# A change to a kernel

A Trainium2 kernel in raw Bass. Each change is traced through the code before it is run; then its result is given, and at the end why.

## The inputs

From the reference program:

~~~python
kernel_name = 'mk_vit_tower_d1_tok_img256_r4_ca8fe8'
~~~

The reference program's inputs, by name, type and shape:

~~~text
x: float32 [16, 1, 224, 224]
L0_tok_W: float32 [64, 64]
L0_tok_b: float32 [64]
L0_attn_Wk: float32 [64, 64]
L0_attn_Wq: float32 [64, 64]
L0_attn_Wv: float32 [64, 64]
L0_attn_Wlr: float32 [64, 1]
L0_attn_blr: float32 [1]
L0_attn_Ws: float32 [2, 64, 64]
L0_attn_bs: float32 [2, 64]
L0_ffn_ln1_w: float32 [64]
L0_ffn_ln2_w: float32 [64]
L0_ffn_wq: float32 [64, 64]
L0_ffn_wk: float32 [32, 64]
L0_ffn_wv: float32 [32, 64]
L0_ffn_wo: float32 [64, 64]
L0_ffn_router_w: float32 [8, 64]
L0_ffn_w1: float32 [8, 170, 64]
L0_ffn_w2: float32 [8, 64, 170]
L0_ffn_w3: float32 [8, 170, 64]
~~~

## The kernel

This version passes the check below. Parts that the changes do not touch are left out, as marked.

~~~python
from contextlib import ExitStack
import numpy as np
import concourse.bass as bass
from concourse import mybir
F32 = mybir.dt.float32
F32R = mybir.dt.float32r
BF16 = mybir.dt.bfloat16
ALU = mybir.AluOpType
ACT = mybir.ActivationFunctionType
AX = mybir.AxisListType
IMAGES = 16
SIDE = 28
TOK = SIDE * SIDE
TP = 112
NT = TOK // TP
D = 64
PATCH = 8
NH, NKV, HD = 4, 2, 16
QK = (NH + NKV) * HD
# ... lines 20 to 30 left out
Q_ROWS = 96
# ... lines 32 to 37 left out
C_FOLD = C_DEN + 128
C_LOW64 = C_FOLD + 64
C_LOW32 = C_LOW64 + 1
C_MAXROW = C_LOW32 + 1
C_RANK = C_MAXROW + NH
C_HALF = C_RANK + NT * NE
C_ALL = C_HALF + NT
def shape_constants():
# ... lines 46 to 48 left out
    for out in range(3):
        for r in range(128):
            part, d = (r % 64) // 16, r % 16
            src = (out * 2 + r // 64) * HD + d
# ... lines 53 to 59 left out
    for r in range(128):
        c[32 * (r // 32) + HD, C_DEN + r // 32] = 1
    c[:, C_FOLD:C_FOLD + 64] = np.concatenate([np.eye(64), np.eye(64)])
    c[64:, C_LOW64] = -1
    c[32:64, C_LOW32] = -1
    for h in range(NH):
# ... lines 66 to 68 left out
    inv = 1.0 / 10000.0 ** (np.arange(0, HD, 2, dtype=np.float32) / HD)
    freqs = np.outer(np.arange(TOK, dtype=np.float32), inv)
    emb = np.concatenate([freqs, freqs], -1)
    sign = np.where(np.arange(HD) < HD // 2, -1, 1).astype(np.float32)
    cos = np.tile(np.cos(emb).T, (NH + NKV, 1))
    sin = np.tile((np.sin(emb) * sign).T, (NH + NKV, 1))
# ... lines 75 to 81 left out
class Steps:
    def __init__(self, eng, sem):
        self.eng, self.sem, self.start, self.n, self.base = eng, sem, 0, 0, 0
    def round(self, i, per):
        self.n, self.base = 0, self.start + i * per
    def link(self, ins):
        self.n += 1
        ins.then_inc(self.sem, 1)
        self.eng.wait_ge(self.sem, self.base + self.n)
def vit_block(nc, A):
    ctx = ExitStack()
    with ctx:
# ... lines 94 to 98 left out
        rope = sb("rope", [QK, 2, TOK])
        sel = sb("sel", [128, 6, 128], F32R)
# ... lines 101 to 112 left out
        NA = 2 * QK + NKV * HD
# ... lines 114 to 124 left out
        wo = sb("wo", [128, D])
        hx_store = nc.dram_tensor("hx_store", (TP, IMAGES, 2 * NT * D), F32, kind="Internal").ap()
        gacc = sb("gacc", [D + 1, 2, D])
        gtmp = sb("gtmp", [D + 1, 2, D])
        pv = sb("pv", [128, TOK])
        patch = pv[0:D + 1, :]
# ... lines 131 to 144 left out
        h2_held, x2_held = sb("h2_held", [TP, NT, D]), sb("x2_held", [TP, NT, D])
        rest = sb("rest", [TP, NT, D])
        sq2 = sb("sq2", [TP, NT, D])
        st2 = sb("st2", [TP, 8, NT])
        xd2 = sb("xd2", [TP, NT, 2, D])
        xd = sb("xd", [TP, NT, 2, D])
        xh = sb("xh", [128, TOK], F32R)
        xs = sb("xs", [128, TOK], F32R)
        xm = sb("xm", [128, TOK], F32R)
        xmh = sb("xmh", [128, TOK], F32R)
        qk = sb("qk", [QK, TOK])
        qkh = sb("qkh", [QK, TOK], F32R)
        qkl = sb("qkl", [QK, TOK], F32R)
        qx = sb("qx", [Q_ROWS, NH, TOK], F32R)
        kx = sb("kx", [Q_ROWS, NKV, TOK], F32R)
        v1 = sb("v1", [TP, NT, NKV, 32])
        mx = sb("mx", [TP, NT, 32])
        pt = sb("pt", [128, 2, NH, TOK])
        mraw = pt[:].rearrange("p a h n -> p (a h n)")[:, 0:2 * PAIRS * PAIR_W]
        rden = sb("rden", [TP, NT, NH])
        ke2 = sb("ke2", [TP, NT, D + 2])
        yn = sb("yn", [128, TOK])
        qk_sin = yn[0:QK, :]
        rt = sb("rt", [TP, 8, NT, NE])
        wt = sb("wt", [TP, NT, 40])
        wth = xmh[0:40, :]
# ... lines 171 to 181 left out
        for s in range(2):
            hid = [hh[0:TP, k // 3, k % 3, :].rearrange("p (t f) -> p t f", f=D) for k in range(6)]
            IM.append(Image(
                patch=(patch, yn[0:D + 1, :])[s], hx_row=(hx_row, hx_b)[s],
                h=(h_in, hx_b[:, 0:NT * D].rearrange("p (t f) -> p t f", f=D))[s],
                x1=(x1, hx_b[:, NT * D:].rearrange("p (t f) -> p t f", f=D))[s],
                xt=(xt[:], cols(xd))[s], at=(at[:], cols(xd2))[s],
# ... lines 189 to 191 left out
                dz=(dz[:], rows(su, 1))[s], dz1=(dz1[:], rows(bw, 0))[s], st=(st, st2)[s], bank=4 * s))
        P = ctx.enter_context(nc.psum_tensor("P", [128, 8, BANK], F32))
        flat = P[:, :, :].rearrange("p b n -> p (b n)")
        def tiles(b):
            return P[0:TP, b, 0:NT * D].rearrange("p (t f) -> p t f", f=D)
        def tok_cols(c):
            t0, t1 = CHUNKS[c]
            return slice(t0 * TP, t1 * TP)
# ... lines 200 to 208 stand in the diff
                next(stages[which], None)
# ... lines 210 to 244 stand in the diff
            sig1 keys_saved alr_ready si1_ready slope1_ready a1_ready values_read z2_ps sig2 si2_ready
            slope2_ready dz2_ready da_ps dz1_ready grad_ps dve_steps grads_summed pool_steps""".split()
        S1 = [{n: sem(f"{n}_{s}") for n in in_first} for s in range(2)]
        def first_pass(eng, image):
# ... lines 249 to 255 stand in the diff
                             (wk_t[:], A["wk_t"]), (wq_t[:], A["wq_t"]), (w1l_t[:], A["w1l_t"]), (ws[:], A["ws"]),
                             (wproj[:, 64:193], A["wproj"]), (wqproj[:, D:], A["wqp"]),
                             (araw[0:64, :], A["attnw"]), (araw[64:128, :], A["attnw"]),
# ... lines 259 to 261 left out
                             (w2[:], A["w2"]), (wo[:], A["wo"])):
                sp.dma_start(dst, src).then_inc(S["loaded"], 16)
            with sp.Fori(0, IMAGES // 2) as r:
# ... lines 265 to 272 left out
            for s in range(2):
                sp.wait_ge(S1[s]["hx_stored"], 16 * (IMAGES // 2) + 16)
# ... lines 275 to 279 left out
            def result_out(i):
                sp.wait_ge(S["out_ready"], i + 2)
# ... lines 282 to 284 left out
            with sp.Fori(0, IMAGES - 3) as i:
                result_out(i)
                hx_in(i + 3)
            for i in range(IMAGES - 3, IMAGES):
                result_out(i)
            sp.wait_ge(S["out_sent"], 16 * IMAGES + 16)
        N_LOADS = 19
        @block.gpsimd
        def _(pool):
            setting = Steps(pool, S["pool_set"])
            settings = [(v1[:], 0.0), (mx[:], 0.0), (wt[:], 0.0), (gacc[:], 0.0),
                        (kx[64:96, :, :].bitcast(F32), 1.0), (wproj[:, 193:194], 0.0),
                        (v1[:, :, :, HD:HD + 1], 1.0)]
# ... lines 298 to 305 left out
            def image(r, s):
# ... lines 307 to 310 left out
                for layer, (given, out, done) in enumerate((("si1_ready", m.sp1, "slope1_ready"),
# ... lines 312 to 314 left out
                    nc.gpsimd.tensor_tensor(out, m.si, m.sg, ALU.mult).then_inc(S["pool_steps"], 1)
                    nc.gpsimd.tensor_tensor(m.sq, m.si, m.sg, ALU.add).then_inc(S["pool_steps"], 1)
# ... lines 317 to 324 left out
            def memory(i):
# ... lines 326 to 330 left out
            def prepare(i):
                pool.wait_ge(S["xd_ps"], 2 * i + 1)
                pool.sem_inc(S["waited"], 1)
                nc.gpsimd.memset(qx[64:96, :, :].bitcast(F32), 0.0).then_inc(S["qx_zero"], 1)
                pool.wait_ge(S["qx_zero"], i + 1)
                yield
            def maxima(i):
                yield
            def scores(i):
                for n, (kb, q0, q1) in enumerate(PIECES):
                    if q0 == kb * TP:
                        for hp in range(2):
                            pool.wait_ge(S["exp_done"], i * 22 + 2 * n + hp + 1)
                            pool.sem_inc(S["waited"], 1)
                            d = pt[0:TP, kb % 2, 2 * hp:2 * hp + 2, kb * TP:(kb + 1) * TP]
                            nc.gpsimd.affine_select(out=d, in_=d, compare_op=ALU.is_ge, fill=0.0, base=0,
                                                    pattern=[[0, 2], [1, TP]], channel_multiplier=-1
# ... lines 348 to 361 stand in the diff
                        if p == 0:
                            pool.sem_inc(S["waited"], 1)
                            ins = nc.gpsimd.tensor_copy(zacc[:, cols], zz[:, g % 2, 0:w])
                        else:
                            ins = nc.gpsimd.tensor_tensor(zacc[:, cols], zacc[:, cols], zz[:, g % 2, 0:w], ALU.add)
                        ins.then_inc(S["z_added"], 1)
                        pool.wait_ge(S["z_added"], 8 * j + g + 1)
                    yield
            second_pass(pool, memory, prepare, maxima, scores, after, experts)
        @block.tensor
        def _(pe):
            mm = nc.tensor.matmul
            def transposes(src, rows, b, ready):
                pe.sem_inc(S["waited"], 1)
                for c, (t0, t1) in enumerate(CHUNKS):
                    for t in range(t0, t1):
                        last = nc.tensor.transpose(P[0:rows, b + c, (t - t0) * TP:(t - t0 + 1) * TP],
                                                   src(t), ident[0:TP, 0:TP])
                    last.then_inc(ready, 1)
            pe.wait_ge(S["loaded"], 16 * N_LOADS)
            pe.wait_ge(S["set_done"], 1)
            mm(P[0:D, 0, 0:D], wk_t[:], ws[0:D, 0, :], start=True, stop=True).then_inc(S["wz0_ps"], 1)
            pe.wait_ge(S["wproj_ready"], 1)
            def tiled(b, lhs, rhs, ready):
                for t in range(NT):
                    last = mm(P[0:TP, b, t * D:(t + 1) * D], lhs(t), rhs, start=True, stop=True)
                last.then_inc(ready, 1)
            def image(r, s):
# ... lines 390 to 394 left out
                tiled(b, lambda t: m.patch[:, tile(t)], tokw[:], S["h_ps"])
# ... lines 396 to 400 left out
                for t in range(NT):
                    o = b * BANK + t * 256
                    last = mm(flat[0:TP, o:o + 194], m.xt[:, tile(t)], wproj[:], start=True, stop=True)
# ... lines 404 to 409 left out
                tiled(b + 2, lambda t: m.at[:, tile(t)], ws[:, 1, :], S["z2_ps"])
# ... lines 411 to 413 left out
                for t in range(NT):
                    mm(P[0:D + 1, b + 3, 256 + D:256 + 2 * D], m.a1[:, t, 0:D + 1], m.dz[:, t, :],
# ... lines 416 to 418 left out
                tiled(b + 2, lambda t: m.xt[0:D, tile(t)], w1l_t[:], S["da_ps"])
# ... lines 420 to 422 left out
                for t in range(NT):
                    last = mm(P[0:D + 1, b + 3, 256:256 + D], m.ke[:, t, 0:D + 1], m.dz1[:, t, :],
# ... lines 425 to 429 left out
            mm(P[0:D, 0, 0:D], wq_t[:], nws[0:D, 0, :], start=True, stop=True).then_inc(S["wz_ps"], 1)
# ... lines 431 to 433 left out
            def turned(src):
                return lambda t: src[:, t, :, :].rearrange("p a f -> p (a f)")
            def memory(i):
# ... lines 437 to 440 left out
                for t in range(NT):
                    last = mm(flat[0:TP, 4 * BANK + t * 128:4 * BANK + t * 128 + 128], xt[:, t * TP:(t + 1) * TP],
# ... lines 443 to 449 left out
                tiled(4, lambda t: at[:, t * TP:(t + 1) * TP], nws[:, 1, :], S["pre_ps"])
                yield
                pe.wait_ge(S["z2_used"], i + 1)
# ... lines 453 to 492 stand in the diff
                        o = (n % 2) * BANK if qt < 4 else 0
                        if n >= 2:
                            pe.wait_ge(S["smax_read"], 28 * i + n - (1 if qt < 4 else 0))
                        keys = (qt + 1) * TP
                        for k0 in range(0, keys, BANK):
                            k1 = min(keys, k0 + BANK)
                            diag = max(k0, qt * TP)
                            mm(flat[0:TP, o + k0:o + k1], qx[:, h, qt * TP:keys], kx[:, h // 2, k0:k1],
                               start=True, stop=diag >= k1)
                            if diag < k1:
# ... lines 503 to 509 stand in the diff
                    for t in range(t0, t1):
                        last = mm(P[64:96, c, (t - t0) * TP:(t - t0 + 1) * TP], mx[:, t, :], ident[0:TP, 0:TP],
                                  start=True, stop=True)
# ... lines 513 to 515 left out
                def weights(n):
                    kb, q0, q1 = PIECES[n]
                    for hp in range(2):
# ... lines 519 to 521 left out
                        for j in range(2):
                            last = mm(P[0:TP, (m % 2) * 2 + j, 0:q1 - q0], kx[:, hp, kb * TP:(kb + 1) * TP],
                                      qx[:, 2 * hp + j, q0:q1], start=True, stop=True)
                        last.then_inc(S["st_ps"], 1)
                def values(n):
# ... lines 527 to 530 left out
                    c = q0 >= 448
                    for h in range(NH):
                        last = mm(P[32 * h:32 * h + 32, 6 + c, q0 - 448 * c:q1 - 448 * c], v1[:, kb, h // 2, :],
                                  pt[0:TP, kb % 2, h, q0:q1], start=(kb == 0), stop=(kb == (6 if c else 3)))
                    last.then_inc(S["pv_ps"], 1)
                weights(0)
                pe.wait_ge(S["out_ready"], i + 1)
                yield
                for n in range(1, len(PIECES) + 1):
                    if n < len(PIECES):
                        weights(n)
                    values(n - 1)
                    yield
# ... lines 544 to 564 stand in the diff
                    c, p, k = n // 12, n // 3 % 4, n % 3
                    m = TAIL_W if k == 2 else MAIN
                    for b, ready, freed in ((2, "h1_ps", "silu_done"), (4, "h3_ps", "hh_ready")):
# ... lines 568 to 570 left out
                        for w in (wmh, wml):
                            last = mm(P[0:m, b + n % 2, 0:width(c)], w[:, o:o + m], xm[:, tok_cols(c)],
                                      start=(w is wmh), stop=(w is wml))
                        last.then_inc(S[ready], 1)
                def down(g):
                    c, p = g // 4, g % 4
                    w = width(c)
                    if g >= 1:
                        pe.wait_ge(S["bw_saved"], 8 * j + g)
                    mm(P[:, 7, 0:w], selp[:, p, :], wts[:, tok_cols(c)], start=True,
# ... lines 581 to 584 left out
                    for e in range(2):
                        mm(P[64 * e:64 * e + 64, 6, 0:w], w2[:, 3 * p + e, :], hh[:, g % 2, e, 0:w], start=True,
                           stop=False)
                    for e in range(2):
# ... lines 589 to 608 stand in the diff
                pe.wait_ge(S["z_added"], 8 * j + 8)
                for t in range(NT):
                    last = mm(P[0:TP, 6, t * D:(t + 1) * D], zacc[:, t * TP:(t + 1) * TP],
# ... lines 612 to 614 left out
            second_pass(pe, memory, prepare, maxima, scores, after, experts)
        @block.scalar
        def _(act):
            copy = lambda out, in_: nc.scalar.activation(out, in_, ACT.Copy)
            def evacuate(dst, rows, b, ps, ready, i, per, n):
                for c in range(2):
                    act.wait_ge(S[ps], i * per + n + c)
                    copy(dst[0:rows, tok_cols(c)], P[0:rows, b + c, 0:width(c)]).then_inc(S[ready], 1)
            act.wait_ge(S["set_done"], 1)
            def image(r, s):
                m, S = IM[s], S1[s]
                b = m.bank
                def evacuate(dst, n):
                    for c in range(2):
                        act.wait_ge(S["xt_ps"], 6 * r + n + c)
                        copy(dst[0:D, tok_cols(c)], P[0:D, b + c, 0:width(c)]).then_inc(S["xt_ready"], 1)
                act.wait_ge(S["h_ps"], r + 1)
                act.wait_ge(S["hx_stored"], 16 * r + 16)
                copy(m.h, tiles(b)).then_inc(S["h_saved"], 1)
                yield
                evacuate(m.xt, 1)
# ... lines 636 to 642 left out
                evacuate(m.at, 3)
# ... lines 644 to 646 left out
                nc.scalar.activation(m.sg, tiles(b + 2), ACT.Sigmoid).then_inc(S["sig2"], 1)
                yield
                evacuate(m.xt, 5)
                yield
            first_pass(act, image)
            def memory(i):
                evacuate(xt, D, 4, "pre_ps", "ar_ready", i, 6, 1)
# ... lines 654 to 656 left out
                nc.scalar.activation(sg[:], zq[:, :, 0:D], ACT.Tanh, scale=0.5).then_inc(S["tanh_z"], 1)
                yield
                evacuate(at, D, 4, "pre_ps", "ar_ready", i, 6, 4)
                yield
                act.wait_ge(S["pre_ps"], 6 * i + 6)
                nc.scalar.activation(sg[:], tiles(4), ACT.Tanh, scale=0.5).then_inc(S["tanh_z2"], 1)
                yield
# ... lines 664 to 682 stand in the diff
                act.wait_ge(S["mxt_ps"], 2 * i + 1)
                for h in range(NH):
                    nc.scalar.activation(qx[64:96, h, tok_cols(0)], P[64:96, 0, 0:width(0)], ACT.Copy,
                                         scale=con[64:96, C_MAXROW + h:C_MAXROW + h + 1]
                                         ).then_inc(S["mrow_act"], 1)
                for n, (kb, q0, q1) in enumerate(PIECES):
                    if kb >= 2:
                        act.wait_ge(S["pv_ps"], 11 * i + first_piece(kb - 1))
                    for hp in range(2):
                        m = 2 * n + hp
                        act.wait_ge(S["st_ps"], 22 * i + m + 1)
                        b = (m % 2) * 2
                        nc.scalar.activation(pt[0:TP, kb % 2, 2 * hp:2 * hp + 2, q0:q1],
# ... lines 696 to 714 stand in the diff
                        act.wait_ge(S["h1_ps"], 24 * j + n + 1)
                        if n >= 2:
# ... lines 717 to 725 stand in the diff
                        if g >= 2:
                            act.wait_ge(S["z_ready"], 8 * j + g - 1)
                        copy(bw[:, g % 2, 0:w], P[:, 7, 0:w]).then_inc(S["bw_saved"], 1)
                    yield
            second_pass(act, memory, prepare, maxima, scores, after, experts)
        @block.vector
        def _(dve):
# ... lines 733 to 737 left out
            def mean_rstd(src, centre, var, rstd, n, link, st=st, sq=sq[:], xc=xc[:]):
                if centre:
                    link(V.reduce_sum(st[:, 0, :], src, axis=AX.X))
                    link(V.tensor_scalar(st[:, 1, :], st[:, 0, :], 1.0 / D, None, ALU.mult))
                    link(V.tensor_tensor(xc, src, over_tiles(st[:, 1, :]), ALU.subtract))
                    src = xc
                link(V.tensor_tensor(sq, src, src, ALU.mult))
                link(V.reduce_sum(st[:, 5, :], sq, axis=AX.X))
                V.tensor_scalar(st[:, 2, :], st[:, 5, :], 1.0 / D, EPS_LN if centre else EPS_RMS, ALU.mult,
                                ALU.add).then_inc(var, 1)
# ... lines 748 to 750 left out
            V.tensor_copy(sel[:], con[:, C_SELH:C_SELH + 768].rearrange("p (o r) -> p o r", o=6))
# ... lines 752 to 754 left out
            for raw, hi, lo, ln in ((araw, wah, wal, 0), (rraw, wrh, wrl, 1), (mraw, wmh, wml, 1)):
                link(V.tensor_scalar(raw[:], raw[:], lnw[:, ln:ln + 1], None, ALU.mult))
# ... lines 757 to 767 left out
            dve.sem_inc(S["out_ready"], 1)
            chains = [Steps(dve, S1[s]["dve_steps"]) for s in range(2)]
            def image(r, s):
                m, S = IM[s], S1[s]
                chains[s].round(r, D1)
# ... lines 773 to 776 left out
                V.tensor_tensor(m.x1, m.xc, over_tiles(m.st[:, 3, :]), ALU.mult).then_inc(S["x1_ready"], 1)
# ... lines 778 to 781 left out
                V.tensor_tensor(m.si, pr[:, :, 0:D], m.sg, ALU.mult).then_inc(S["si1_ready"], 1)
                dve.wait_ge(S["si1_ready"], r + 1)
                V.tensor_tensor(m.a1[:, :, 0:D], m.ke[:, :, 0:D], m.si, ALU.add).then_inc(S["a1_ready"], 1)
# ... lines 785 to 787 left out
                link(V.tensor_scalar(m.st[:, 6, :], m.st[:, 4, :], MAX_ALR * 2.0 / D, None, ALU.mult))
# ... lines 789 to 791 left out
                V.tensor_tensor(m.si, tiles(b + 2), m.sg, ALU.mult).then_inc(S["si2_ready"], 1)
                dve.wait_ge(S["si2_ready"], r + 1)
                link(V.tensor_tensor(m.xc, m.xc, m.si, ALU.add))
                link(V.tensor_tensor(m.dp, m.xc, over_tiles(m.st[:, 6, :]), ALU.mult))
                dve.wait_ge(S["slope2_ready"], r + 1)
                V.tensor_tensor(m.dz, m.dp, m.sp2, ALU.mult).then_inc(S["dz2_ready"], 1)
# ... lines 798 to 800 left out
                link(V.tensor_tensor(m.xc, tiles(b + 2), m.dp, ALU.add))
                V.tensor_tensor(m.dz1, m.xc, m.sp1, ALU.mult).then_inc(S["dz1_ready"], 1)
                yield
                dve.wait_ge(S["grad_ps"], r + 1)
                V.tensor_tensor(gacc[:], gacc[:], P[0:D + 1, b + 3, 256:256 + 2 * D].rearrange(
                    "p (l n) -> p l n", l=2), ALU.add).then_inc(S["grads_summed"], 1)
                dve.wait_ge(S["grads_summed"], r + 2)
                assert chains[s].n == D1, chains[s].n
                yield
            first_pass(dve, image)
            link(V.tensor_scalar(gtmp[:], gacc[:], -1.0, None, ALU.mult))
            link(V.tensor_tensor(gtmp[:], gacc[:], gtmp[:], ALU.max))
            link(V.tensor_scalar(gtmp[:], gtmp[:], EPS_ADAM, None, ALU.add))
            link(V.reciprocal(gtmp[:], gtmp[:]))
            link(V.tensor_tensor(gtmp[:], gacc[:], gtmp[:], ALU.mult))
            link(V.tensor_scalar(gtmp[:], gtmp[:], LR, None, ALU.mult))
            link(V.tensor_scalar(nws[:], ws[:], 1.0 - LR * WD, None, ALU.mult))
# ... lines 818 to 823 left out
            def normed(src, i, link, stats, squares, var, rstd, count, dup, ready):
                mean_rstd(src, False, S[var], S[rstd], count, link, stats, squares)
                V.tensor_tensor(dup[:], src.unsqueeze(2).broadcast_to([TP, NT, 2, D]),
                                stats[:, 3, :].unsqueeze(2).unsqueeze(3).broadcast_to([TP, NT, 2, D]),
                                ALU.mult).then_inc(S[ready], 1)
            def low_parts(dst, high, low, b, given, ready, i):
                r = dst.shape[0]
                for c in range(2):
                    dve.wait_ge(S[given], 2 * i + c + 1)
                    V.scalar_tensor_tensor(dst[:, tok_cols(c)], high[:, tok_cols(c)].bitcast(F32),
                                           con[0:r, low:low + 1], P[0:r, b + c, 0:width(c)], ALU.mult,
                                           ALU.add).then_inc(S[ready], 1)
            pre = Steps(dve, S["pre_steps"])
            post = Steps(dve, S["post_steps"])
            route = Steps(dve, S["route_steps"])
            def memory(i):
                pre.round(i, D_MEMORY)
                yield
                zq = flat[0:TP, 4 * BANK:4 * BANK + NT * 128].rearrange("p (t f) -> p t f", f=128)
                dve.wait_ge(S["tanh_z"], i + 1)
                pre.link(V.scalar_tensor_tensor(sq[:], sg[:], 1.0, zq[:, :, 0:D], ALU.add, ALU.mult))
                V.scalar_tensor_tensor(a1[:, :, 0:D], sq[:], 0.5, zq[:, :, D:], ALU.mult,
                                       ALU.add).then_inc(S["a1_used"], 1)
                dve.wait_ge(S["a1_used"], i + 1)
                pre.link(V.tensor_tensor(h2[:], a1[:, :, 0:D], h_in, ALU.add))
# ... lines 849 to 851 left out
                dve.wait_ge(S["tanh_z2"], i + 1)
                V.scalar_tensor_tensor(sq[:], sg[:], 1.0, tiles(4), ALU.add, ALU.mult).then_inc(S["z2_used"], 1)
                dve.wait_ge(S["z2_used"], i + 1)
                pre.link(V.scalar_tensor_tensor(h2[:], sq[:], 0.5, h2[:], ALU.mult, ALU.add))
                yield
                mean_rstd(h2[:], True, S["var_pre"], S["rstd_pre"], 2 * i + 1, pre.link)
                pre.link(V.tensor_tensor(x2[:], xc[:], over_tiles(st[:, 3, :]), ALU.mult))
                normed(x2[:], i, pre.link, st, sq[:], "var_pre", "rstd_pre", 2 * i + 2, xd, "xd_ready")
                assert pre.n == D_MEMORY, pre.n
                yield
            def prepare(i):
                low_parts(xs, xh, C_LOW64, 0, "xh_ready", "xs_ready", i)
# ... lines 864 to 883 stand in the diff
                        n = qt * NH + h
                        dve.wait_ge(S["smax_ps"], 28 * i + n + 1)
# ... lines 886 to 892 stand in the diff
                dve.wait_ge(S["held"], i + 1)
                dve.wait_ge(S["mxt_ps"], 2 * i + 2)
                for h in range(NH):
                    V.tensor_scalar(qx[64:96, h, tok_cols(1)], P[64:96, 1, 0:width(1)],
                                    con[64:96, C_MAXROW + h:C_MAXROW + h + 1], None,
                                    ALU.mult).then_inc(S["mrow_dve"], 1)
                yield
            rank = con[0:TP, C_RANK:C_RANK + NT * NE].rearrange("p (t e) -> p t e", e=NE)
            def after(i):
# ... lines 902 to 924 stand in the diff
                dve.wait_ge(S["logit_ps"], i + 1)
                lg = P[0:TP, 7, 0:NT * NE].rearrange("p (t e) -> p t e", e=NE)
                link(V.reduce_max(st2[:, 0, :], lg, axis=AX.X))
                V.tensor_tensor(rs(0), lg, over_tiles(st2[:, 0, :], NE), ALU.subtract).then_inc(S["logit_read"], 1)
                yield
                dve.wait_ge(S["exp_r"], i + 1)
# ... lines 931 to 936 stand in the diff
                    link(V.tensor_tensor(rs(3), src, over_tiles(st2[:, 4 + k, :], NE), ALU.is_equal))
                    link(V.tensor_tensor(rs(3), rs(3), rank, ALU.mult))
                    link(V.reduce_max(st2[:, 6, :], rs(3), axis=AX.X))
                    link(V.tensor_tensor(rs(4 + k), rank, over_tiles(st2[:, 6, :], NE), ALU.is_equal))
                    if k == 0:
                        link(V.scalar_tensor_tensor(rs(2), rs(4), -2.0, rs(1), ALU.mult, ALU.add))
                        src = rs(2)
                    yield
                link(V.tensor_tensor(rs(5), rs(5), rs(4), ALU.add))
                link(V.tensor_tensor(rs(1), rs(1), rs(5), ALU.mult))
                link(V.reduce_sum(st2[:, 6, :], rs(1), axis=AX.X))
                link(V.tensor_scalar(st2[:, 6, :], st2[:, 6, :], EPS_TOP, None, ALU.add))
                link(V.reciprocal(st2[:, 6, :], st2[:, 6, :]))
                link(V.tensor_tensor(wt[:, :, 0:NE], rs(1), over_tiles(st2[:, 6, :], NE), ALU.mult))
                V.tensor_copy(wt[:, :, 32:40], wt[:, :, 0:NE]).then_inc(S["wt_ready"], 1)
                yield
                low_parts(wts, wth, C_LOW32, 6, "wth_ready", "wts_ready", i)
# ... lines 954 to 962 stand in the diff
                        g = n // 3
                        dve.wait_ge(S["silu_done"], 24 * j + n + 1)
                        dve.wait_ge(S["h3_ps"], 24 * j + n + 1)
                        if g >= 2:
                            dve.wait_ge(S["y_ps"], 8 * j + g - 1)
# ... lines 968 to 975 stand in the diff
                        if g >= 2:
                            dve.wait_ge(S["z_added"], 8 * j + g - 1)
                        V.tensor_tensor(zz[:, g % 2, 0:w], bw[:, g % 2, 0:w], P[:, 6, 0:w],
                                        ALU.mult).then_inc(S["z_ready"], 1)
                    yield
                dve.wait_ge(S["fold_ps"], j + 1)
# ... lines 982 to 988 stand in the diff
    return next(n for n, p in enumerate(PIECES) if p[0] == kb)
def lay_out(x, L0_tok_W, L0_tok_b, L0_attn_Wk, L0_attn_Wq, L0_attn_Wv, L0_attn_Wlr, L0_attn_blr, L0_attn_Ws,
# ... lines 991 to 993 left out
    patches = x.reshape(IMAGES, n, PATCH, n, PATCH).transpose(2, 4, 0, 1, 3).reshape(D, IMAGES * TOK)
# ... lines 995 to 999 left out
    half = HD // 2
    swap = (np.arange(QK) // HD) * HD + (np.arange(QK) % HD + half) % HD
# ... lines 1002 to 1015 left out
    wo = zero(128, D)
    for h in range(NH):
        wo[32 * h:32 * h + HD] = L0_ffn_wo[:, h * HD:(h + 1) * HD].T
    con, rope = shape_constants()
    out = {
        "con": con, "rope": rope, "patches": patches,
# ... lines 1022 to 1026 left out
        "w13": w13, "w2": w2, "wo": wo,
    }
    return {k: np.ascontiguousarray(v) for k, v in out.items()}
def kernel(**inputs):
# ... lines 1031 to 1035 left out
    out = nc.dram_tensor("out_tokens", (IMAGES * TOK, D), F32, kind="ExternalOutput").ap()
# ... lines 1037 to 1039 left out
    return r.results[0]["out_tokens"].reshape(IMAGES, TOK, D)
~~~

## The check

Each version is built for the chip and then run in the instruction-level simulator with its race detector on. The run must end, and the outputs must be finite and agree with the reference within bounds. A version can fail by a data race, a semaphore race, a deadlock, NaN or inf, wrong values, a read of memory that it has not written, or a refusal by the build. The simulator fills memory that was never written with NaN and refuses most reads of bytes that still belong to an earlier tile.

## Change 1, to the kernel above

~~~diff
--- before.py
+++ after.py
@@ -200,9 +200,11 @@
         def width(c):
             return (CHUNKS[c][1] - CHUNKS[c][0]) * TP
         def spread_rows(copy, o, c):
-            dst, first, b = kx if o == 2 else qx, 0 if o == 2 else 2 * o, (2 * o + c) % 4
+            dst, first, b = kx if o == 2 else qx, 0 if o == 2 else 2 * o, c
             copy(dst[0:64, first, tok_cols(c)], P[0:64, b, 0:width(c)])
             return copy(dst[0:64, first + 1, tok_cols(c)], P[64:128, b, 0:width(c)])
+        def is_image(i, which):
+            return isinstance(i, int) and i == which
         def in_turn(*stages):
             order, stages = stages[0], list(stages[1:])
             for which in order:
@@ -210,35 +212,34 @@
             for stage in stages:
                 for _ in stage:
                     pass
-        def second_pass(eng, memory, prepare, maxima, scores, after, experts):
-            experts_and_maxima = [0, 1] * 28
-            scores_and_memory = [0, 0, 1] * 6
-            after_and_prepare = [0, 1] * 4
+        def second_pass(eng, memory, prepare, maxima, scores, after, experts, sum_up=lambda i: None):
+            scores_and_memory = [0, 1, 0, 1, 0, 0, 1, 0, 0, 1, 0, 1]
+            experts_and_rest = [0, 1, 0, 1, 0, 2, 0, 1, 0, 2, 0, 1, 2, 0, 2, 0, 1, 2, 0, 2, 0, 2] + [0, 3] * 20
             def round_(i, first=False, last=False):
                 if first:
                     in_turn([], memory(i))
                     in_turn([], prepare(i))
                     in_turn([], maxima(i))
-                else:
-                    in_turn(experts_and_maxima, experts(i - 1), maxima(i))
+                before = iter(()) if first else experts(i - 1)
                 if last:
                     in_turn([], scores(i))
-                    in_turn([], after(i))
-                    in_turn([], experts(i))
+                    in_turn(experts_and_rest, before, after(i), iter(()), iter(()))
                 else:
                     in_turn(scores_and_memory, scores(i), memory(i + 1))
-                    in_turn(after_and_prepare, after(i), prepare(i + 1))
+                    in_turn(experts_and_rest, before, after(i), prepare(i + 1), maxima(i + 1))
+                sum_up(i)
             round_(0, first=True)
             with eng.Fori(1, IMAGES - 1) as i:
                 round_(i)
             round_(IMAGES - 1, last=True)
+            in_turn([], experts(IMAGES - 1))
         names = """loaded set_done weights_split wz0_ps wproj_ready dve_steps
             nws_ready wz_ps wqproj_ready hx_back hx_free pre_ps ar_ready a1_used
             xd_ready xd_ps xh_ready xs_ready qk_ps v_saved rope_done qkh_ready qkl_ready spread_ps qx_zero
             smax_ps smax_read mxt_ps mrow_act mrow_dve st_ps exp_done diag_done pv_ps pv_saved den_ps
             yn_ready rden_ready rdent_ps wo_ps logit_ps logit_read exp_r wt_ready wt_ps wth_ready wts_ready bw_ps
             bw_saved h1_ps h3_ps hh_ready y_ps z_ready z_added fold_ps out_ready out_sent
-            pool_set waited tanh_z tanh_z2 rope_read rows_act rows_dve held post_steps pre_steps route_steps z2_used rest_ready
+            pool_set waited tanh_z tanh_z2 rope_read rows_act rows_dve held post_steps pre_steps route_steps z2_used wo_used rest_ready
             rstd_post rstd_pre silu_done var_post var_pre xd2_ps xd2_ready xm_ready xmh_ready""".split()
         S = {n: sem(n) for n in names}
         in_first = """patch_in patch_used h_ps h_saved var_ready rstd_ready x1_ready hx_stored xt_ps xt_ready proj_ps
@@ -249,7 +250,7 @@
             with eng.Fori(0, IMAGES // 2) as r:
                 in_turn([0, 1] * 9, image(r, 0), image(r, 1))
         block = ctx.enter_context(nc.Block())
-        D1, D_MEMORY, D_AFTER, D_ROUTER = 9, 11, 4, 21
+        D1, D_MEMORY, D_AFTER, D_ROUTER = 9, 11, 3, 21
         @block.sync
         def _(sp):
             for dst, src in ((con[:], A["con"]), (rope[:], A["rope"]), (tokw[:], A["tokw"]),
@@ -348,14 +349,16 @@
                                                     ).then_inc(S["diag_done"], 1)
                     yield
             def after(i):
-                yield
-                yield
+                for k in range(3):
+                    yield
                 rstd(st2, "var_post", "rstd_post", i + 1)
                 yield
             def experts(j):
-                for n in range(27):
-                    if n % 3 == 2 and n > 2:
-                        g = n // 3 - 1
+                yield
+                yield
+                for n in range(28):
+                    if n % 3 == 0 and n > 3:
+                        g = n // 3 - 2
                         c, p = g // PAIRS, g % PAIRS
                         w, cols = width(c), tok_cols(c)
                         pool.wait_ge(S["z_ready"], 8 * j + g + 1)
@@ -453,40 +456,43 @@
                 yield
             def prepare(i):
                 pe.wait_ge(S["xd_ready"], i + 1)
+                if not is_image(i, 0):
+                    pe.wait_ge(S["yn_ready"], 2 * i)
                 transposes(turned(xd), 128, 0, S["xd_ps"])
                 yield
                 pe.wait_ge(S["xs_ready"], 2 * i + 2)
+                if not is_image(i, 0):
+                    pe.wait_ge(S["wo_used"], i)
                 for c in range(2):
+                    if c == 1:
+                        pe.wait_ge(S["rope_read"], 2 * i + 1)
                     for k in range(2):
                         for w in (wah, wal):
-                            last = mm(P[0:QK, 2 - 2 * c + k, 0:width(c)], w[:, k * QK:(k + 1) * QK],
+                            last = mm(P[0:QK, k, 0:width(c)], w[:, k * QK:(k + 1) * QK],
                                       xs[:, tok_cols(c)], start=(w is wah), stop=(w is wal))
                     last.then_inc(S["qk_ps"], 1)
-                pe.wait_ge(S["rope_read"], 2 * i + 1)
+                    yield
+                pe.wait_ge(S["rope_read"], 2 * i + 2)
                 for t in range(NT):
                     for w in (wah, wal):
-                        last = mm(P[0:TP, 2, t * 32:(t + 1) * 32], xs[:, t * TP:(t + 1) * TP], w[:, 2 * QK:],
+                        last = mm(P[0:TP, 0, t * 32:(t + 1) * 32], xs[:, t * TP:(t + 1) * TP], w[:, 2 * QK:],
                                   start=(w is wah), stop=(w is wal))
                 last.then_inc(S["qk_ps"], 1)
                 yield
-                yield
                 pe.wait_ge(S["qkl_ready"], i + 1)
+                pe.wait_ge(S["v_saved"], i + 1)
                 for o in range(3):
                     for c in range(2):
-                        n = 2 * o + c
-                        if o == 2:
-                            pe.wait_ge(S["rows_act" if c == 0 else "rows_dve"], 3 * i + 1)
-                        if n == 2:
-                            pe.wait_ge(S["v_saved"], i + 1)
-                        b = n % 4
-                        mm(P[:, b, 0:width(c)], sel[0:QK, o, :], qkh[:, tok_cols(c)], start=True, stop=False)
-                        mm(P[:, b, 0:width(c)], sel[0:QK, 3 + o, :], qkl[:, tok_cols(c)], start=False,
+                        if o:
+                            pe.wait_ge(S["rows_act" if c == 0 else "rows_dve"], 3 * i + o)
+                        mm(P[:, c, 0:width(c)], sel[0:QK, o, :], qkh[:, tok_cols(c)], start=True, stop=False)
+                        mm(P[:, c, 0:width(c)], sel[0:QK, 3 + o, :], qkl[:, tok_cols(c)], start=False,
                            stop=True).then_inc(S["spread_ps"], 1)
+                    yield
+            def maxima(i):
+                pe.wait_ge(S["qx_zero"], i + 1)
                 pe.wait_ge(S["rows_act"], 3 * i + 3)
                 pe.wait_ge(S["rows_dve"], 3 * i + 3)
-                yield
-            def maxima(i):
-                pe.wait_ge(S["qx_zero"], i + 1)
                 for qt in range(NT):
                     for h in range(NH):
                         n = qt * NH + h
@@ -503,7 +509,8 @@
                                 last = mm(flat[0:TP, o + diag:o + k1], idb[:],
                                           maskb[:, diag - qt * TP:k1 - qt * TP], start=False, stop=True)
                         last.then_inc(S["smax_ps"], 1)
-                        yield
+                        if qt >= 4 or h % 2:
+                            yield
             def scores(i):
                 pe.wait_ge(S["smax_read"], 28 * i + 28)
                 for c, (t0, t1) in enumerate(CHUNKS):
@@ -544,21 +551,17 @@
             def after(i):
                 pe.wait_ge(S["pv_saved"], 2 * i + 2)
                 for t in range(NT):
-                    last = mm(P[0:TP, 4, t * NH:(t + 1) * NH], pv[:, t * TP:(t + 1) * TP],
+                    last = mm(P[0:TP, 0, t * NH:(t + 1) * NH], pv[:, t * TP:(t + 1) * TP],
                               con[:, C_DEN:C_DEN + NH], start=True, stop=True)
                 last.then_inc(S["den_ps"], 1)
+                yield
                 pe.wait_ge(S["rden_ready"], i + 1)
-                transposes(turned(xd2), 128, 4, S["rdent_ps"])
+                transposes(turned(xd2), 128, 0, S["rdent_ps"])
                 yield
                 pe.wait_ge(S["yn_ready"], 2 * i + 2)
-                for t in range(NT):
-                    last = mm(P[0:TP, 6, t * D:(t + 1) * D], yn[:, t * TP:(t + 1) * TP], wo[:], start=True,
-                              stop=True)
-                last.then_inc(S["wo_ps"], 1)
-                yield
-                yield
-                pe.wait_ge(S["xd2_ready"], i + 1)
-                transposes(turned(xd2), 128, 4, S["xd2_ps"])
+                if not is_image(i, IMAGES - 1):
+                    pe.wait_ge(S["xs_ready"], 2 * i + 4)
+                tiled(0, lambda t: yn[:, t * TP:(t + 1) * TP], wo[:], S["wo_ps"])
                 yield
             def experts(j):
                 def up(n):
@@ -589,20 +592,24 @@
                         last = mm(P[64 * e:64 * e + 64, 6, 0:w], w2[64 * e:64 * e + TAIL, 3 * p + 2, :],
                                   hh[64 * e:64 * e + TAIL, g % 2, 2, 0:w], start=False, stop=True)
                     last.then_inc(S["y_ps"], 1)
+                pe.wait_ge(S["xd2_ready"], j + 1)
+                transposes(turned(xd2), 128, 4, S["xd2_ps"])
+                yield
                 pe.wait_ge(S["xm_ready"], 2 * j + 2)
                 for t in range(NT):
                     for w in (wrh, wrl):
                         last = mm(P[0:TP, 7, t * NE:(t + 1) * NE], xm[:, t * TP:(t + 1) * TP], w[:],
                                   start=(w is wrh), stop=(w is wrl))
                 last.then_inc(S["logit_ps"], 1)
-                for n in range(26):
+                yield
+                for n in range(27):
                     if n < 24:
                         up(n)
-                    if n == 3:
+                    if n == 4:
                         pe.wait_ge(S["wt_ready"], j + 1)
                         transposes(lambda t: wt[:, t, :], 40, 6, S["wt_ps"])
-                    if n % 3 == 1 and n > 1:
-                        if n == 4:
+                    if n % 3 == 2 and n > 2:
+                        if n == 5:
                             pe.wait_ge(S["wts_ready"], 2 * j + 2)
                         down(n // 3 - 1)
                     yield
@@ -664,19 +671,20 @@
             def prepare(i):
                 evacuate(xh, 128, 0, "xd_ps", "xh_ready", i, 2, 1)
                 yield
+                yield
+                yield
                 act.wait_ge(S["qk_ps"], 3 * i + 3)
-                v = P[0:TP, 2, 0:NT * 32].rearrange("p (t g d) -> p t g d", g=NKV, d=HD)
+                v = P[0:TP, 0, 0:NT * 32].rearrange("p (t g d) -> p t g d", g=NKV, d=HD)
                 for g in range(NKV):
                     last = copy(v1[:, :, g, 0:HD], v[:, :, g, :])
                 last.then_inc(S["v_saved"], 1)
-                yield
                 act.wait_ge(S["rope_done"], i + 1)
                 copy(qkh[:], qk[:]).then_inc(S["qkh_ready"], 1)
                 yield
                 for o in range(3):
                     act.wait_ge(S["spread_ps"], 6 * i + 2 * o + 1)
                     spread_rows(copy, o, 0).then_inc(S["rows_act"], 1)
-                yield
+                    yield
             def maxima(i):
                 yield
             def scores(i):
@@ -696,19 +704,18 @@
                                              P[0:TP, b:b + 2, 0:q1 - q0], ACT.Exp,
                                              scale=float(HD) ** -0.5).then_inc(S["exp_done"], 1)
                     yield
-            def after(i):
                 act.wait_ge(S["pv_ps"], 11 * i + 11)
                 for c in range(2):
                     copy(pv[:, tok_cols(c)], P[:, 6 + c, 0:width(c)]).then_inc(S["pv_saved"], 1)
-                yield
-                yield
-                yield
-                evacuate(xmh, 128, 4, "xd2_ps", "xmh_ready", i, 2, 1)
+            def after(i):
                 yield
             def experts(j):
+                evacuate(xmh, 128, 4, "xd2_ps", "xmh_ready", j, 2, 1)
+                yield
                 act.wait_ge(S["logit_read"], j + 1)
                 nc.scalar.activation(rt[:, 1, :, :], rt[:, 0, :, :], ACT.Exp).then_inc(S["exp_r"], 1)
-                for n in range(26):
+                yield
+                for n in range(27):
                     if n < 24:
                         w = width(n // 12)
                         r = TAIL_W if n % 3 == 2 else MAIN
@@ -717,9 +724,9 @@
                             act.wait_ge(S["hh_ready"], 24 * j + n - 1)
                         nc.scalar.activation(su[0:r, n % 2, 0:w], P[0:r, 2 + n % 2, 0:w],
                                              ACT.Silu).then_inc(S["silu_done"], 1)
-                    if n == 3:
+                    if n == 4:
                         evacuate(wth, 40, 6, "wt_ps", "wth_ready", j, 2, 1)
-                    if n % 3 == 1 and n > 1:
+                    if n % 3 == 2 and n > 2:
                         g = n // 3 - 1
                         w = width(g // 4)
                         act.wait_ge(S["bw_ps"], 8 * j + g + 1)
@@ -864,20 +871,19 @@
                 yield
                 for c in range(2):
                     dve.wait_ge(S["qk_ps"], 3 * i + c + 1)
-                    b = 2 - 2 * c
-                    V.tensor_tensor(qk[:, tok_cols(c)], P[0:QK, b, 0:width(c)], rope[:, 0, tok_cols(c)], ALU.mult)
-                    V.tensor_tensor(qk_sin[:, tok_cols(c)], P[0:QK, b + 1, 0:width(c)], rope[:, 1, tok_cols(c)],
+                    V.tensor_tensor(qk[:, tok_cols(c)], P[0:QK, 0, 0:width(c)], rope[:, 0, tok_cols(c)], ALU.mult)
+                    V.tensor_tensor(qk_sin[:, tok_cols(c)], P[0:QK, 1, 0:width(c)], rope[:, 1, tok_cols(c)],
                                     ALU.mult).then_inc(S["rope_read"], 1)
+                    yield
                 dve.wait_ge(S["rope_read"], 2 * i + 2)
                 V.tensor_tensor(qk[:], qk[:], qk_sin[:], ALU.add).then_inc(S["rope_done"], 1)
-                yield
                 dve.wait_ge(S["qkh_ready"], i + 1)
                 V.tensor_tensor(qkl[:], qk[:], qkh[:].bitcast(F32), ALU.subtract).then_inc(S["qkl_ready"], 1)
                 yield
                 for o in range(3):
                     dve.wait_ge(S["spread_ps"], 6 * i + 2 * o + 2)
                     spread_rows(V.tensor_copy, o, 1).then_inc(S["rows_dve"], 1)
-                yield
+                    yield
             def maxima(i):
                 for qt in range(NT):
                     for h in range(NH):
@@ -886,7 +892,8 @@
                         o = (n % 2) * BANK if qt < 4 else 0
                         V.reduce_max(mx[:, qt, h:h + 1], flat[0:TP, o:o + (qt + 1) * TP],
                                      axis=AX.X).then_inc(S["smax_read"], 1)
-                        yield
+                        if qt >= 4 or h % 2:
+                            yield
             def scores(i):
                 V.tensor_copy(h2_held[:], h2[:])
                 V.tensor_copy(x2_held[:], x2[:]).then_inc(S["held"], 1)
@@ -902,23 +909,25 @@
                 post.round(i, D_AFTER)
                 link = post.link
                 dve.wait_ge(S["den_ps"], i + 1)
-                link(V.reciprocal(rden[:], P[0:TP, 4, 0:NT * NH].rearrange("p (t h) -> p t h", h=NH)))
+                link(V.reciprocal(rden[:], P[0:TP, 0, 0:NT * NH].rearrange("p (t h) -> p t h", h=NH)))
                 V.tensor_copy(xd2[:].rearrange("p t a (b n) -> p t (a b) n", n=32),
                               rden[:].unsqueeze(3).broadcast_to([TP, NT, NH, 32])).then_inc(S["rden_ready"], 1)
+                yield
                 for c in range(2):
                     dve.wait_ge(S["rdent_ps"], 2 * i + c + 1)
-                    V.tensor_tensor(yn[:, tok_cols(c)], pv[:, tok_cols(c)], P[:, 4 + c, 0:width(c)],
+                    V.tensor_tensor(yn[:, tok_cols(c)], pv[:, tok_cols(c)], P[:, c, 0:width(c)],
                                     ALU.mult).then_inc(S["yn_ready"], 1)
                 yield
                 dve.wait_ge(S["wo_ps"], i + 1)
-                link(V.tensor_tensor(x2_held[:], x2_held[:], tiles(6), ALU.add))
+                V.tensor_tensor(x2_held[:], x2_held[:], tiles(0), ALU.add).then_inc(S["wo_used"], 1)
+                dve.wait_ge(S["wo_used"], i + 1)
+                yield
+                normed(x2_held[:], i, link, st2, sq2[:], "var_post", "rstd_post", i + 1, xd2, "xd2_ready")
+                assert post.n == D_AFTER, post.n
+                yield
+            def sum_up(i):
                 V.tensor_tensor(rest[:], h2_held[:], x2_held[:], ALU.add).then_inc(S["rest_ready"], 1)
-                yield
-                normed(x2_held[:], i, link, st2, sq2[:], "var_post", "rstd_post", i + 1, xd2, "xd2_ready")
-                yield
-                low_parts(xm, xmh, C_LOW64, 4, "xmh_ready", "xm_ready", i)
-                yield
-                assert post.n == D_AFTER, post.n
+                dve.wait_ge(S["rest_ready"], i + 1)
             def router(i):
                 route.round(i, D_ROUTER)
                 link = route.link
@@ -931,6 +940,7 @@
                 link(V.reduce_sum(st2[:, 1, :], rs(1), axis=AX.X))
                 link(V.reciprocal(st2[:, 1, :], st2[:, 1, :]))
                 link(V.tensor_tensor(rs(1), rs(1), over_tiles(st2[:, 1, :], NE), ALU.mult))
+                yield
                 src = rs(1)
                 for k in range(2):
                     link(V.reduce_max(st2[:, 4 + k, :], src, axis=AX.X))
@@ -954,9 +964,12 @@
                 assert route.n == D_ROUTER, route.n
                 yield
             def experts(j):
+                low_parts(xm, xmh, C_LOW64, 4, "xmh_ready", "xm_ready", j)
+                yield
                 routing = router(j)
                 next(routing)
-                for n in range(27):
+                yield
+                for n in range(28):
                     if n < 24:
                         w = width(n // 12)
                         r = TAIL_W if n % 3 == 2 else MAIN
@@ -968,8 +981,8 @@
                         V.tensor_tensor(hh[0:r, g % 2, n % 3, 0:w], su[0:r, n % 2, 0:w],
                                         P[0:r, 4 + n % 2, 0:w], ALU.mult).then_inc(S["hh_ready"], 1)
                     next(routing, None)
-                    if n % 3 == 2 and n > 2:
-                        g = n // 3 - 1
+                    if n % 3 == 0 and n > 3:
+                        g = n // 3 - 2
                         w = width(g // 4)
                         dve.wait_ge(S["y_ps"], 8 * j + g + 1)
                         dve.wait_ge(S["bw_saved"], 8 * j + g + 1)
@@ -982,7 +995,7 @@
                 dve.wait_ge(S["out_sent"], j * 16 + 16)
                 V.tensor_tensor(res[:], rest[:], tiles(6), ALU.add).then_inc(S["out_ready"], 1)
                 yield
-            second_pass(dve, memory, prepare, maxima, scores, after, experts)
+            second_pass(dve, memory, prepare, maxima, scores, after, experts, sum_up)
 PIECES = [(kb, q0, q1) for kb in range(NT)
           for q0, q1 in (((kb * TP, 448), (448, TOK)) if kb < 4 else ((kb * TP, TOK),))]
 def first_piece(kb):
~~~

### Trace

1. Hunks in order.
   - `spread_rows`: PSUM bank becomes `c` instead of `(2 * o + c) % 4`. `is_image` is new.
   - `second_pass`: new stage lists. In a round, `scores(i)` with `memory(i + 1)` now comes first, then `experts(i - 1)` with `after(i)`, `prepare(i + 1)`, `maxima(i + 1)`, then `sum_up(i)`. `experts(IMAGES - 1)` runs after the last round.
   - Names: `wo_used` added. `D_AFTER` goes from 4 to 3.
   - Pool: `after` has three empty stages; `experts` is shifted by two stages and one `n`.
   - PE: `prepare` on banks 0 and 1; `maxima` two heads per stage for qt < 4; `after` on banks 0 and 1; `experts` takes the xd2 transposes (banks 4, 5).
   - ACT: v from bank 0; the pv copy moves to the end of `scores`; xmh moves to `experts`.
   - DVE: rope from banks 0 and 1; den and wo from bank 0; `low_parts(xm...)` moves to `experts`; `rest` moves to `sum_up`.

2. Stage counts. `experts_and_rest` has seven 2s, and PE `prepare` has seven stages (transposes, qk c=0, qk c=1, v, three spreads). DVE has seven (xs, c=0, c=1, add/qkl, three spreads). ACT pads with three yields and also reaches seven. `maxima` has 8 stages for qt < 4 and 12 for qt >= 4, so 20, matching `[0, 3] * 20`. The counts agree.

3. `D_AFTER`: the links are the reciprocal, the square and the `reduce_sum` in `mean_rstd` without centring, which is three. wo now uses `wo_used` in place of a link. `assert post.n == D_AFTER` holds on the printed lines.

4. Banks 0 and 1 between `after(i)` and `prepare(i + 1)`. PE's `prepare(i + 1)` waits `yn_ready` 2(i+1), so DVE has read the rden transposes from both banks. wo goes to bank 0 after `xs_ready` 2i+4, so `low_parts` has read bank 0. The qk matmuls wait `wo_used` i+1. v in bank 0 waits `rope_read` for both chunks. The spreads wait `v_saved`, then `rows_act` or `rows_dve` at 3i+o. All accesses there are ordered.

5. `yn` and its alias `qk_sin = yn[0:QK, :]`. Could rope for image i+1 overwrite yn before wo reads it? DVE writes `qk_sin` after `qk_ps`, which PE gives only after `wo_used`, and `wo_used` follows `wo_ps`. Closed by `pe.wait_ge(S["wo_used"], i)`.

6. xd2: image i-1's normed rows, then image i's rden. DVE runs the first stage of `experts(i - 1)` first; its `low_parts` waits `xmh_ready`, which ACT gives after `xd2_ps`. The rden copy into xd2 comes after that on DVE, so the earlier transposes have read their rows.

7. st2: the router uses rows 0, 1, 4, 5, 6 and `normed` in `after` uses 5, 2, 3. On DVE the router's k = 1 stage falls at n = 2 and its last st2 use at n = 3; `normed` comes next in the list, after n = 3. The router is linked throughout, so the shared row 5 is dead by then.

8. The expert shift: PE `down(0)` at n = 5, ACT bw at n = 5, DVE zz at n = 6, Pool at n = 6. The last is g = 7 at PE n = 26 and DVE n = 27, inside loops of 27 and 28. wt: `wt_ready` is reached at DVE n = 3 and PE waits for it at n = 4. This part is consistent.

9. The reordering of `experts(i - 1)` against `scores(i)` has to be held against every wait that counted experts as already done. PE's `scores` has, unchanged and outside every hunk:
   `weights(0)`
   `pe.wait_ge(S["out_ready"], i + 1)`
   Who increments `out_ready`? `dve.sem_inc(S["out_ready"], 1)` once before the passes, and in DVE's `experts(j)` tail `V.tensor_tensor(res[:], rest[:], tiles(6), ALU.add).then_inc(S["out_ready"], 1)`. SP's `sp.wait_ge(S["out_ready"], i + 2)` for image i fits exactly that: after `experts(0)` the value is 2.

10. By hand. Round 0: `scores(0)` needs `out_ready` >= 1, and the value is 1, so it goes through. `before = iter(())` there, so no experts run, and the value stays 1 at the end of round 0.
    Round 1, the first trip of `eng.Fori(1, IMAGES - 1)`: PE enters `in_turn(scores_and_memory, scores(i), memory(i + 1))`. Its first `scores(1)` stage issues the mx transposes and `weights(0)`, then waits `out_ready` >= 2. The increment to 2 comes only from DVE's tail of `experts(0)`.

11. Can DVE reach that tail without PE? In round 1 DVE's `experts(0)` is also after `scores(1)`; its first stage waits `xmh_ready`, ACT's xmh waits `xd2_ps`, and PE gives `xd2_ps` for image 0 only in the first stage of `experts(0)`: `transposes(turned(xd2), 128, 4, S["xd2_ps"])`. On PE's instruction stream that sits behind the blocked wait. The tail itself also waits on `fold_ps`, from PE's last expert stage. The cycle is PE wait, then DVE res, then PE fold, then PE wait again.
    In the earlier order `experts(i - 1)` came before `scores(i)` on PE, so the same threshold was already reachable. The first-round path avoids it only because the initial increment covers i = 0.

12. Could something else raise `out_ready`? Lines 757 to 766 of DVE setup are left out, but SP's thresholds tie image i's result to i + 2, so a starting value above 1 would let SP send a result before it exists. The printed increments fix the value at 1 after round 0.

13. Does an earlier fault occur in round 0? `is_image(0, 0)` skips the two waits that would need an image -1; `is_image(0, IMAGES - 1)` is false, so PE waits `xs_ready` 4 after image 1's xd transposes, which DVE's `low_parts` serves in its stage just before wo. `sum_up(0)` writes `rest` before any `res` read. Later, `sum_up(i)` overwrites `rest` right after `res` reads it, both on VectorE, whose queue the Trainium skill's PSUM page calls strict FIFO; that lies beyond round 1's block anyway. Nothing in round 0 fails first on the printed lines.

14. Weighing: the wait in step 10 is met on every schedule in the first trip of the loop, and it blocks PE on work queued behind it on PE. The bank and alias changes close. The forecast is a hang at `pe.wait_ge(S["out_ready"], i + 1)` with i = 1, with DVE, ACT, Pool and SP then stopping behind it.

Verdict before the run: it deadlocks (chance of passing: 3 in 100).

### Result

The version deadlocked.

~~~text
DeadlockException: Deadlock detected!
simulate(): machine quiescent with 7 timeline(s) still parked — deadlock:
  Core 0: DVE waits for ACT, ACT waits for PE, PE waits for DVE.
  The program has branches, so an instruction said to be still to come may never run.
  Core 0: DVE is stuck at I-4005 (TensorScalarPtr, kernel.py:851): tanh_z (Sem160) is 2 and must be >= 3. ACT I-2985 (Activation, kernel.py:664) would add 1, but comes 8 instructions after I-2969, where ACT is stuck.
  Core 0: ACT is stuck at I-2969 (Activation, kernel.py:625): pre_ps (Sem111) is 12 and must be >= 13. PE I-1302 (Matmult, kernel.py:381) would add 1, but comes 5 instructions after I-4967, where PE is stuck; 5 more instructions would add to it.
  Core 0: PE is stuck at I-4967 (FusedRegOps, just before kernel.py:381): out_ready (Sem156) is 1 and must be >= 2. DVE I-4547 (TensorTensor, kernel.py:996) would add 1, but comes 267 instructions after I-4005, where DVE is stuck; 2 more instructions would add to it.
  Core 0: PL is stuck at I-313 (EventSemaphore, just before kernel.py:347): exp_done (Sem131) is 24 and must be >= 27. ACT I-2957 (Activation, kernel.py:703) adds 1 on each pass of its loop, and ACT is stuck in that loop at I-2969; 43 more instructions would add to it.
  Core 0: SP is stuck at I-4956 (FusedRegOps, just before kernel.py:283): out_ready (Sem156) is 1 and must be >= 2. DVE I-4547 (TensorTensor, kernel.py:996) would add 1, but comes 267 instructions after I-4005, where DVE is stuck; 2 more instructions would add to it.
~~~

## Trying a fix

Step 10 found it. PE's message has `out_ready` at 1 where `scores(1)` needs 2; the DVE increment at kernel.py:996 belongs to `experts(0)`, now queued behind. Before `scores(i)` only `experts(i - 2)` has run, which brings `out_ready` to i, so the threshold must be i.

~~~diff
--- before.py
+++ after.py
@@ -542,5 +542,5 @@
                     last.then_inc(S["pv_ps"], 1)
                 weights(0)
-                pe.wait_ge(S["out_ready"], i + 1)
+                pe.wait_ge(S["out_ready"], 1 if is_image(i, 0) else i)
                 yield
                 for n in range(1, len(PIECES) + 1):
~~~

`experts(i - 2)` is the last user of bank 6 before `values(0)` of image i, and its `res` leaves `out_ready` at i, so the lower count still protects the bank and is reachable in every round. Round 0 keeps its old threshold of 1. The next increment needs `fold_ps` from PE code behind this wait, so it cannot race. The new risk is the overlap of `experts`, `after` and `prepare`, not yet run, where left-out aliases or waits may hide a second fault. Chance of passing: 84 in 100.

The patched version failed with a data race.

~~~text
RaceCondition: Single-core race (core 0)
WRITE(rest) without proper synchronization with prior op READ(rest) which is DVE instruction #578, but this WRITE is only synchronized with DVE instructions through #576.
Prior Instruction I-4547 : DVE TensorTensor wait:S[out_sent]>=R[DVE_tmp_4544] out=[dt.float32@dz_set:[[448, 112], [1, 448]]] in=[dt.float32@rest_set:[[448, 112], [1, 448]], dt.float32@P_set+3072:[[4096, 112], [1, 448]]] op=AluOpType.add  update:S[out_ready]++1
Current Instruction I-4548 : DVE TensorTensor out=[dt.float32@rest_set:[[448, 112], [1, 448]]] in=[dt.float32@h2_held_set:[[448, 112], [1, 448]], dt.float32@x2_held_set:[[448, 112], [1, 448]]] op=AluOpType.add  update:S[rest_ready]++1
~~~

### A second try, on top of the first

The run shows that the first fault is gone and another that it hid now shows. In the old order `rest` was written in `after(i)`, well after `res` had read it. The change's `sum_up(i)` follows the tail of `experts(i - 1)` directly. I-4547 reads `rest` for `res` and raises `out_ready`; I-4548, the next DVE instruction, overwrites `rest`. DVE has waited on its own work only through #576, and the read is #578, so queue order is all that separates the two, and the race detector refuses that. The write must wait for the read's own increment. The setup adds 1 to `out_ready` and each `experts(j)` adds 1, so after `experts(i - 1)` it is i + 1. A wait in `sum_up` at that count also holds for i = 0.

~~~diff
--- before.py
+++ after.py
@@ -927,4 +927,5 @@
                 yield
             def sum_up(i):
+                dve.wait_ge(S["out_ready"], i + 1)
                 V.tensor_tensor(rest[:], h2_held[:], x2_held[:], ALU.add).then_inc(S["rest_ready"], 1)
                 dve.wait_ge(S["rest_ready"], i + 1)
~~~

The wait names exactly the increment of the `res` read, which DVE has already issued, so it closes the race and cannot deadlock; round 0 meets it with the setup's 1. The later copies into `h2_held` and `x2_held` follow the existing wait on `rest_ready`. The run had completed nearly all of round 1, so most of the new overlap is exercised. A reuse that first appears in round 2 or in the last round remains the risk. Chance of passing: 85 in 100.

The patched version passed the check.

The run confirms the whole kernel in the simulator, later rounds and the last one included; it was not run on a chip. The patch cures both faults and keeps the new order of change 1. The lowered threshold was run alone and ended the deadlock; the wait in `sum_up` was run only together with it.

## Why change 1 failed

The first rule comes from the code and the message: a wait cannot ask for an increment that itself depends on work queued behind that wait. Before the change, `experts(i - 1)` stood ahead of `scores(i)`, so the threshold i + 1 could be reached.

The second comes from the race report: the check wants a compute engine's write over a buffer ordered after its last read by a wait, direct or through other engines, or an explicit drain, on the same engine too. Whether a chip would go wrong on this pair was not run. The old threshold gave that as well. PE passed it only after `res` had read `rest`, and `after(i)` wrote `rest` behind PE's later work. At the lowered count it no longer does.

A chip would likely hang on the first fault: the hang page of the Trainium skill names unsatisfiable semaphore waits as a cause (not run).

The trace in hindsight. Steps 9 to 11 decided it and hold; step 10 has the count, "the value stays 1 at the end of round 0", against a threshold of 2 in round 1. Step 2 overcounts ACT's padding: the diff adds two empty stages, since the first of the three yields in a row ends the xh evacuation; the total of seven stands. Step 12 gives the left-out lines as 757 to 766, where the listing says 757 to 767; it argued the starting value from SP's thresholds and the printed increments, and the 1 in the message bears it out.

Step 11's loop through `fold_ps` is a real dependency, but the engines parked earlier, in `memory(2)`: DVE on `tanh_z` and ACT on `pre_ps`, so DVE never reached the wait on `xmh_ready`. `exp_done` at 24 is 22 + 2, which confirms that `weights(0)` of image 1 was issued.

Step 13 says that the two skipped waits would need an image -1; at image 0 their counts would be 0, which is always met. It saw the overwrite of `rest` right after `res` reads it and passed it on FIFO order, which does not state completion. The first try ran that case without a wait, and the check refused it as a race. The patched version adds the wait.

To carry over. When a software pipeline moves one image's stage behind the next image's, recount every semaphore threshold that assumed the old order. For a threshold that is lowered, find each buffer it also protected.
